# A change to a kernel

A Trainium2 kernel in raw Bass. Each change is traced through the code before it is run; then its result is given, and at the end why.

## The inputs

The reference program's inputs, by name, type and shape:

~~~text
x: float32 [4096, 128]
adj: float32 [4096, 4096]
L0_gnn_x2: float32 [4096, 128]
L0_gnn_eps1: float32 [1]
L0_gnn_eps2: float32 [1]
L0_gnn_W1: float32 [3, 128, 128]
L0_gnn_b1: float32 [3, 128]
L0_gnn_W2: float32 [3, 128, 128]
L0_gnn_b2: float32 [3, 128]
L0_gnn_Wm: float32 [128, 256]
L0_gnn_bm: float32 [128]
L1_gnn_W: float32 [128, 128]
L1_gnn_b: float32 [128]
~~~

## The kernel

This version passes the check below. Parts that the changes do not touch are left out, as marked.

~~~python
from contextlib import ExitStack
import concourse.bass as bass
from concourse import mybir
F32 = mybir.dt.float32
F32R = mybir.dt.float32r
ALU = mybir.AluOpType
ACT = mybir.ActivationFunctionType
P = 128
N = 4096
QUARTERS = 4
QW = N // QUARTERS
KB = QW // P
HB = KB // 2
JB = N // P
PAIRS = JB // 2
CW = 512
CH = QW // CW
M = 2 * CH
LAYERS = 3
RAW = 4
RAW2 = 4
SPLIT = 4
SPLIT2 = SPLIT + 2
LN_EPS = 1e-5
LAST = QUARTERS - 1
QUADS = tuple((0, 1, LAST * 2 + c) + tuple(m for m in range(2, JB // 4) if m != LAST * 2 + c) for c in range(CH))
HALF_UNITS = JB // CH
TW = CW // 2
TAIL = ((0, 4), (4, 6), (6, 8))
TINY = 1.1754944e-38
W1_AT = 0
W2_AT = W1_AT + LAYERS * P
WM_AT = W2_AT + LAYERS * P
WO_AT = WM_AT + 2 * P
BM_AT = WO_AT + P
BO_AT = BM_AT + P
B1_AT = BO_AT + P
B2_AT = B1_AT + LAYERS
EPS_AT = B2_AT + LAYERS
PARAMS = EPS_AT + 2
PE_DENSE = ({3: 0, 5: 1, 8: 2}, {1: 0, 3: 1, 5: 2})
PE_MERGE = (10, 7)
PE_PROJECT = 1
PE_WARM = 8
AHEAD_OF_PE = (SPLIT, SPLIT2)
ACT_EVACUATE = (2, 4)
ACT_RELU = tuple({k + ahead: l for k, l in plan.items()} for plan, ahead in zip(PE_DENSE, AHEAD_OF_PE))
DVE_RESIDUAL = tuple(k + ahead for k, ahead in zip(PE_MERGE, AHEAD_OF_PE))
STATISTICS = (2, 4)
TB = 32
GROUPS = P // TB
DVE_AGGREGATE = tuple(k + 1 + KB // s for k, s in zip(DVE_RESIDUAL, STATISTICS))
DVE_TURN = (5, 4)
DVE_BASE = 10
DVE_BASE_LAST = 20
DVE_LAST_BIAS = 30
DVE_SHIFT = tuple(k + 2 for k in DVE_AGGREGATE)
ACT_NORM = (22, 20)
ACT_COPY_AY = 3
DVE_MAKE_Y = (KB + 4, 2 * KB + 4, 3 * KB + 4, 22)
NORM_BLOCKS = (2, 4)
ACT_ROUND_Y = tuple(k + 1 for k in DVE_MAKE_Y)
DVE_SPLIT_Y = tuple(k + 2 for k in DVE_MAKE_Y)
AHEAD = 3
AHEAD2 = 5
DVE_RESIDUAL2 = PE_PROJECT + SPLIT2
DVE_STATISTICS2 = DVE_RESIDUAL2 + KB
ACT_SQUARES = DVE_STATISTICS2 + 1
DVE_VARIANCE2 = ACT_SQUARES + KB
DVE_SHIFT2 = DVE_VARIANCE2 + 2
ACT_NORM2 = DVE_SHIFT2 + 1
X_PIECES = [(0, 0, 2), (0, 2, 4), (0, 4, KB), (1, 0, KB), (2, 0, KB), (3, 0, KB)]
X_PIECE_AT = {KB * q + k: i for i, (q, k, _) in enumerate(X_PIECES)}
X_PIECE_START = [2 * P * P * sum(k1 - k0 for _, k0, k1 in X_PIECES[:i]) for i in range(len(X_PIECES))]
X_AFTER = {1: 1, 3: 2, 7: 3, 12: 4, 20: 5}
def build(nc, a_t, head, early, x12, params, out):
    with ExitStack() as ctx:
        def sb(name, shape, dt=F32):
            return ctx.enter_context(nc.sbuf_tensor(name, shape, dt))
        def sem(name):
            return ctx.enter_context(nc.semaphore(name))
        x1hi = sb("x1hi", [P, QUARTERS, QW], F32R)
        x1lo = sb("x1lo", [P, QUARTERS, QW], F32R)
        with ExitStack() as first_use:
            x2s = first_use.enter_context(nc.sbuf_tensor("x2s", [P, QUARTERS, 2, QW], F32R))
            hlo = first_use.enter_context(nc.sbuf_tensor("hlo", [P, M, CW], F32R))
# ... lines 87 to 89 left out
        with ExitStack() as first_layer:
            rowsum = first_layer.enter_context(nc.sbuf_tensor("rowsum", [P, QW], F32))
            turned = first_layer.enter_context(nc.sbuf_tensor("turned", [P, QW], F32))
        alo_extra = sb("alo_extra", [P, SPLIT2 - SPLIT, QW], F32R)
        x2hi, x2lo = x2s[:, :, 0, :], x2s[:, :, 1, :]
        xn = sb("xn", [P, QUARTERS, QW])
# ... lines 96 to 117 left out
        rstd = sb("rstd", [P, KB])
        nshift = sb("nshift", [P, KB])
        zsum = sb("zsum", [P, KB])
        nmean = sb("nmean", [P, KB])
        squares = sb("squares", [P, KB])
        degc = sb("degc", [P, KB])
        degpos = sb("degpos", [P, KB])
        degpow = sb("degpow", [P, KB])
        dall = sb("dall", [P, QUARTERS, KB])
        ps = [ctx.enter_context(nc.psum_tensor(f"ps{i}", [P, CW], F32)) for i in range(M)]
        pd = ctx.enter_context(nc.psum_tensor("pd", [P, M, CW], F32))
        merged = pd[:, 0:2, :].rearrange("p c (k d) -> p (c k) d", d=P)
        merged_last = lambda k: pd[:, 1 + k // TAIL[2][0], (k % 4) * P:(k % 4 + 1) * P] if k >= HB else merged[:, k, :]
        totals = pd[:, 2, 0:QW // TB]
        params_in = sem("params_in")
        x_in = [sem(f"x_in{i}") for i in range(len(X_PIECES))]
        half_in = [sem(f"half_in{c}") for c in range(CH)]
        even_in = [None] + [sem(f"even_in{p}") for p in range(1, RAW)]
        raw_in = [sem(f"raw_in{i}") for i in range(RAW)]
        raw2_in = [sem(f"raw2_in{i}") for i in range(RAW2)]
        unit_in = [sem(f"unit_in{i}") for i in range(RAW + RAW2)]
        x_hi = sem("x_hi")
        x_split = sem("x_split")
        hi_ready = sem("hi_ready")
        lo_ready = sem("lo_ready")
# ... lines 143 to 160 left out
        z_ready = sem("z_ready")
# ... lines 162 to 169 left out
        xn_ready = sem("xn_ready")
# ... lines 171 to 174 left out
        base_ready = sem("base_ready")
# ... lines 176 to 179 left out
        project_done = sem("project_done")
        out_ready = sem("out_ready")
# ... lines 182 to 184 left out
        ay_added = sem("ay_added")
# ... lines 186 to 192 left out
        def x_piece(i):
            _, k0, k1 = X_PIECES[i]
            at = X_PIECE_START[i]
            return x12[at:at + P * 2 * (k1 - k0) * P].rearrange("(p t w) -> p t w", p=P, t=2)
        def wait(eng, s, value):
            if not isinstance(value, int) or value > 0:
                eng.wait_ge(s, value)
# ... lines 200 to 202 left out
        def raw_tile(layer, n):
            p = n // 2
            if layer == 0:
                return raw[:, p % RAW, n % 2, :]
            p %= RAW + RAW2
            return raw[:, p, n % 2, :] if p < RAW else raw2[:, p - RAW, n % 2, :]
        def wait_raw1(eng, q, n):
            s, turn = n // 2 % (RAW + RAW2), n // 2 // (RAW + RAW2)
            per_quarter = 16 * PAIRS // (RAW + RAW2)
            if s < RAW:
                eng.wait_ge(raw_in[s], q * per_quarter + 16 * (QUARTERS * PAIRS // RAW + turn + 1))
            else:
                eng.wait_ge(raw2_in[s - RAW], q * per_quarter + 16 * (turn + 1))
        def unit(n):
            c, i = n // HALF_UNITS, n % HALF_UNITS
            return c, 4 * QUADS[c][i // 2] + 2 * (i % 2)
        def wait_unit(eng, n):
            s, turn = n // 2 % (RAW + RAW2), n // 2 // (RAW + RAW2)
            if n % 2 == 0:
                eng.wait_ge(unit_in[s], 16 * (turn + 1))
            else:
                wait_raw1(eng, LAST, n)
        def squares_of(n):
            c, j = unit(n)
            k = j - LAST * KB - c * KB // CH
            return [t * CW + (k + t) * P for t in range(2)] if 0 <= k < KB // CH else []
        def identities_last(n):
            return LAST * KB + sum(len(squares_of(i)) for i in range(n + 1))
        def slot(layer, q, n):
            return (q * JB + n) % SPLIT2 if layer == 1 else n % SPLIT
        def ring_hi(layer, q, n):
            i = slot(layer, q, n)
            if i >= SPLIT:
                m = 2 * (i - SPLIT)
                return hhi[:, m:m + 2, :].rearrange("p m w -> p (m w)")
            return ahi[:, i, :]
        def ring_lo(layer, q, n):
            i = slot(layer, q, n)
            return alo_extra[:, i - SPLIT, :] if i >= SPLIT else alo[:, i, :]
        def used_ahead(layer, q, n):
            at = q * JB + (layer * QUARTERS * JB + n + 1)
            if layer == 1 and q * JB + n >= SPLIT:
                return at - SPLIT2 if q * JB + n >= SPLIT2 else 0
            return at - SPLIT
        def identities(q, n):
            return q * KB + min(max(n - q * KB + 1, 0), KB)
        def bias_rows(at):
            return par[:, at:at + P].rearrange("p (o d) -> p o d", o=1).to_broadcast([P, KB, P])
        def quarter(t, q):
            if isinstance(q, int):
                return t[:, q, :].rearrange("p (k d) -> p k d", d=P)
            return t[:, bass.ds(q, 1), :].rearrange("p o (k d) -> p (o k) d", d=P)
        block = ctx.enter_context(nc.Block())
        @block.sync
        def _(sp):
            def load_x(i):
                q, k0, k1 = X_PIECES[i]
                if q == 2:
                    sp.wait_ge(x_split, 2 * 3)
                if q == 3:
                    sp.wait_ge(x_split, 2 * 4)
                place = 2 * (q % 2)
                sp.dma_start(xn[:, place:place + 2, k0 * P:k1 * P], x_piece(i)).then_inc(x_in[i], 16)
            for c in range(CH):
                sp.dma_start(raw[:, 0, 0, c * CW:(c + 1) * CW], head[c]).then_inc(half_in[c], 16)
            sp.dma_start(raw[:, 0, 1], early[0]).then_inc(raw_in[0], 16)
            load_x(1)
# ... lines 270 to 275 left out
            def load(dst, p):
                src = a_t[p] if isinstance(p, int) else a_t[bass.ds(p, 1)].rearrange("o p t i -> (o p) t i")
                return sp.dma_start(dst, src)
            def load0(g, s):
                sp.wait_ge(raw_used, g * RAW + (s + 1 - RAW))
                load(raw[:, s], g * RAW + s).then_inc(raw_in[s], 16)
            def load2(g):
                sp.wait_ge(block_used, (QUARTERS - 1) * JB + (g + 1) * KB)
                load(raw2[:, g], RAW + g).then_inc(raw2_in[g], 16)
# ... lines 285 to 309 left out
            for m in range(PAIRS):
# ... lines 311 to 314 left out
                for r, done in enumerate((unit_in[s], landed)):
                    sp.dma_start(dst[:, r, :].rearrange("p (t w) -> p t w", w=CW),
                                 a_t[pair + r][:, :, c * CW:(c + 1) * CW]).then_inc(done, 16)
            for g, (k0, k1) in enumerate(TAIL):
                sp.wait_ge(tail_ready[g], 1)
                sp.dma_start(out[LAST][:, k0 * P:k1 * P], outn[:, k0 * P:k1 * P]).then_inc(tail_written, 16)
            sp.wait_ge(tail_written, 16 * len(TAIL))
        @block.tensor
        def _(pe):
            def products(q, layer, n, stationary, first_wait):
# ... lines 325 to 334 left out
                if not first:
                    wait(pe, hi_ready, at)
                lo_seen = False
                for b, c, k in order:
                    if k == 1 and not lo_seen and not first:
                        wait(pe, lo_ready, at)
                        lo_seen = True
                    whi, wlo = stationary[b]
# ... lines 343 to 356 left out
                mm.then_inc(block_used, 1)
            def dense(q, l, plan):
                for m in range(M):
                    if plan == 0:
# ... lines 361 to 370 left out
            def merge(q):
                wait(pe, h_ready, q * (4 * M) + 4 * M)
                wait(pe, partial_ready, q + 1)
                pe.matmul(totals, same_place[:, :], partial[:, :], start=True, stop=True, skip_group_check=True)
                for k in range(KB):
                    for b in range(2):
                        mm = pe.matmul(merged[:, k, :], h[:, CH * b + k // 4, (k % 4) * P:(k % 4 + 1) * P],
                                       par[:, WM_AT + b * P:WM_AT + (b + 1) * P],
                                       start=(k % 4 == 0 and b == 0), stop=(k % 4 == 3 and b == 1),
                                       skip_group_check=True)
                mm.then_inc(merge_done, 1)
            def mlp_step(q, n, plan):
                if n in PE_DENSE[plan]:
                    if n == min(PE_DENSE[plan]):
                        wait(pe, raw_used, q * PAIRS + PAIRS)
                        wait(pe, z_ready, q)
                        wait(pe, deg_ready, 2 * q)
                    dense(q, PE_DENSE[plan][n], plan)
                if n == PE_MERGE[plan]:
                    merge(q)
            def layer0_quarter(q, before):
                def empty(bank):
                    if before is not None:
                        wait(pe, h_ready, before * (4 * M) + (bank + 1))
                for n in range(JB):
                    if before is None and n in X_PIECE_AT:
                        pe.wait_ge(x_split, 2 * X_PIECE_AT[n] + (2 if n else 1))
                    products(q, 0, n, ((x1hi, x1lo), (x2hi, x2lo)), empty)
                    if before is not None:
                        mlp_step(before, n, 0)
            def project(q, chunks=CH, blocks=range(KB)):
                wait(pe, ay_copied, q * CH + chunks)
                pe.wait_ge(z_ready, q + QUARTERS)
                for k in blocks:
                    to, first = (merged_last(k), blocks[0]) if q is LAST else (merged[:, k, :], k - k % 4)
                    mm = pe.matmul(to, h[:, k // 4, (k % 4) * P:(k % 4 + 1) * P],
                                   par[:, WO_AT:WO_AT + P], start=(k == first),
                                   stop=(k % 4 == 3 or k == blocks[-1]), skip_group_check=True)
                mm.then_inc(project_done, 1)
            def unit_products(n, cols, open_bank, bank, opens, closes):
                c, j = unit(n)
                hi, lo = ring_hi(1, LAST, n), ring_lo(1, LAST, n)
                for t in range(2):
                    at = slice(t * CW + cols.start, t * CW + cols.stop)
                    for k, (w, a) in enumerate(((x1hi, hi), (x1lo, hi), (x1hi, lo))):
                        if open_bank and t == 0 and k == 2:
                            pe.wait_ge(lo_ready, (QUARTERS + LAST) * JB + n + 1)
                        mm = pe.matmul(bank, block_of(w, j + t), a[:, at], start=(n == opens and t == 0 and k == 0),
                                       stop=(n == closes and t == 1 and k == 2), skip_group_check=True)
                return mm
            def last_quarter():
                for n in range(JB - SPLIT):
                    c = n // HALF_UNITS
                    pe.wait_ge(hi_ready, (QUARTERS + LAST) * JB + n + 1)
                    if n % HALF_UNITS == 0:
                        pe.wait_ge(ay_copied, (LAST - 1) * CH + c + 1)
                    mm = unit_products(n, slice(0, CW), True, ps[c][:, :], c * HALF_UNITS, (c + 1) * HALF_UNITS - 1)
                    mm.then_inc(block_used, 1)
                    if n == PE_PROJECT:
                        project(LAST - 1)
                    if n == HALF_UNITS + PE_PROJECT + 1:
                        project(LAST, 1, range(KB // CH))
                for half in range(2):
                    for n in range(JB - SPLIT, JB):
                        if half == 0:
                            pe.wait_ge(hi_ready, (QUARTERS + LAST) * JB + n + 1)
                        mm = unit_products(n, slice(half * TW, (half + 1) * TW), half == 0, ps[1 + half][:, 0:TW],
                                           (None, JB - SPLIT)[half], JB - 1)
                        if half:
                            mm.then_inc(block_used, 1)
                            if n == JB - SPLIT + 1:
                                project(LAST, 2, range(*TAIL[1]))
                    if half == 0:
                        mm.then_inc(ay_done, 1)
            def layer1_quarter(q, before):
                def empty(bank):
                    if before is None:
                        wait(pe, h_ready, (QUARTERS - 1) * 4 * M + bank + 1)
                    else:
                        wait(pe, ay_copied, before * CH + (bank + 1))
                for n in range(JB):
                    if before is None and n % KB == 0:
                        pe.wait_ge(y_ready, n // KB + 1)
                    products(q, 1, n, ((x1hi, x1lo),), empty)
                    if before is None:
                        mlp_step(QUARTERS - 1, n, 1)
                    elif n == PE_PROJECT:
                        project(before)
            pe.wait_ge(warm_ready, 1)
            for k in range(PE_WARM):
                pe.matmul(pd[:, 3, 0:P], identity[:, :], identity[:, :], start=True, stop=True)
            layer0_quarter(0, None)
            pe.wait_ge(const_ready, 2 + GROUPS)
            pe.wait_ge(params_in, 16)
            pe.wait_ge(wlo_ready, 1)
            with pe.Fori(1, QUARTERS) as q:
                layer0_quarter(q, q - 1)
            layer1_quarter(0, None)
            for q in range(1, QUARTERS - 1):
                layer1_quarter(q, q - 1)
            last_quarter()
            pe.wait_ge(ay_added, 1)
            project(LAST, 3, range(*TAIL[2]))
        @block.scalar
        def _(act):
            def round_x(i, pair=(0, 1)):
                q, k0, k1 = X_PIECES[i]
                act.wait_ge(x_in[i], 16)
                for b in pair:
                    act.activation(x_hi_parts[b][:, q, k0 * P:k1 * P], xn[:, 2 * (q % 2) + b, k0 * P:k1 * P],
                                   ACT.Copy).then_inc(x_hi, 1)
            def round_a(q, layer, n):
                p = n // 2
                if layer == 0:
                    start = isinstance(q, int) and q == 0 and p < RAW
                    if start and n == 0:
                        for c in range(CH):
                            act.wait_ge(half_in[c], 16)
                            act.activation(ahi[:, 0, c * CW:(c + 1) * CW], raw[:, 0, 0, c * CW:(c + 1) * CW],
                                           ACT.Copy).then_inc((hi_half, hi_ready)[c], 1)
                            if c == 0:
                                round_x(0, (1,))
                        return
                    if start and n % 2 == 0:
                        act.wait_ge(even_in[p], 16)
                    elif n % 2 == 0 or start:
# ... lines 497 to 509 left out
            def round_h(q, l, m):
                wait(act, h_ready, q * (4 * M) + (M * l + m + 1))
                act.activation(hhi[:, m, :], h[:, m, :], ACT.Copy).then_inc(hhi_ready, 1)
            def evacuate(q):
                for m in range(M):
                    if m < M - 1:
                        wait(act, ax_done, q * (M - 1) + (m + 1))
                    else:
                        wait(act, block_used, q * JB + JB)
                    act.activation(h[:, m, :], ps[m][:, :], ACT.Identity,
                                   scale=gain[:, m // CH:m // CH + 1]).then_inc(h_ready, 1)
            def relu(q, l, plan):
                for m in range(M):
                    wait(act, dense_done, q * (LAYERS * M) + (M * l + m + 1))
                    at = (B1_AT, B2_AT)[m // CH] + l
                    act.activation(h[:, m, :], pd[:, m, :], ACT.Relu,
                                   bias=par[:, at:at + 1]).then_inc(h_ready, 1)
                    if plan == 0 and l < LAYERS - 1:
                        round_h(q, l + 1, m)
            def normalise(done, dst, ready, blocks):
                wait(act, norm_ready, done)
                for k in blocks:
                    i = act.activation(dst(k), z[:, k, :], ACT.Identity,
                                       scale=rstd[:, k:k + 1], bias=nshift[:, k:k + 1])
                    if k % HB == HB - 1:
                        i.then_inc(ready, 1)
            def mlp_step(q, n, plan):
                if n == ACT_EVACUATE[plan]:
                    evacuate(q)
                if plan == 0 and n in (ACT_EVACUATE[0] + 1, ACT_EVACUATE[0] + 2):
                    for m in range(CH):
                        round_h(q, 0, CH * (n - ACT_EVACUATE[0] - 1) + m)
                if n in ACT_RELU[plan]:
                    relu(q, ACT_RELU[plan][n], plan)
                at, size = ACT_NORM[plan], NORM_BLOCKS[plan]
                if at <= n < at + KB // size:
                    if isinstance(q, int):
                        to = lambda k: xn[:, q, k * P:(k + 1) * P]
                    else:
                        to = lambda k: xn[:, bass.ds(q, 1), k * P:(k + 1) * P].rearrange("p o d -> p (o d)")
                    normalise(q + 1, to, xn_ready, range(size * (n - at), size * (n - at + 1)))
            def round_y(g):
                act.wait_ge(yt_ready, g + 1)
                act.wait_ge(block_used, (QUARTERS - 1) * JB + KB * (g + 1))
                act.activation(x1hi[:, g, :], yt[:, :, :].rearrange("p k d -> p (k d)"),
                               ACT.Copy).then_inc(yhi_ready, 1)
            def copy_ay(q):
                for c in range(CH):
                    if c < CH - 1:
                        wait(act, ay_done, q * (CH - 1) + (c + 1))
                    else:
                        wait(act, block_used, q * JB + (QUARTERS * JB + JB))
                    act.activation(h[:, c, :], ps[c][:, :], ACT.Copy).then_inc(ay_copied, 1)
            def square(q, blocks):
                if blocks[0] == 0:
                    wait(act, nmean_ready, q + 1)
                    wait(act, out_written, q * 16)
                for k in blocks:
                    act.activation(outn[:, k * P:(k + 1) * P], z[:, k, :], ACT.Square, bias=nmean[:, k:k + 1],
                                   accum_out=squares[:, k:k + 1]).then_inc(squares_ready, 1)
            to_outn = lambda k: outn[:, k * P:(k + 1) * P]
            def finish(q, k):
                if k == 0:
                    wait(act, out_written, q * 16)
                normalise(q + (QUARTERS + 1), to_outn, out_ready, (k, k + 1))
            def store(q):
                wait(act, out_ready, q * 2 + 2)
                act.dma_start(out[q], outn[:, :]).then_inc(out_written, 16)
            def layer0_quarter(q, before):
                for n in range(JB):
                    round_a(q, 0, n)
                    if before is not None:
                        mlp_step(before, n, 0)
                    elif n in X_AFTER:
                        round_x(X_AFTER[n])
                    if q is QUARTERS - 1 and n in ACT_ROUND_Y[:QUARTERS - 1]:
                        round_y(ACT_ROUND_Y.index(n))
            def layer1_quarter(q, before):
                for n in range(JB):
                    round_a(q, 1, n)
                    if before is None:
                        mlp_step(QUARTERS - 1, n, 1)
                        if n == ACT_ROUND_Y[QUARTERS - 1]:
                            round_y(QUARTERS - 1)
                    else:
                        if n == ACT_COPY_AY:
                            copy_ay(before)
                        if ACT_SQUARES <= n < ACT_SQUARES + KB:
                            square(before, (n - ACT_SQUARES,))
                        if ACT_NORM2 <= n < ACT_NORM2 + KB // 2:
                            finish(before, 2 * (n - ACT_NORM2))
                        if n == ACT_NORM2 + KB // 2:
                            store(before)
                        if q == LAST and n == HALF_UNITS + SPLIT2 - 1:
                            act.wait_ge(block_used, (QUARTERS + LAST) * JB + HALF_UNITS)
                            act.activation(h[:, 0, :], ps[0][:, :], ACT.Copy).then_inc(ay_copied, 1)
            _, k0, k1 = X_PIECES[0]
            act.dma_start(xn[:, 0:2, k0 * P:k1 * P], x_piece(0)).then_inc(x_in[0], 16)
            round_x(0, (0,))
            layer0_quarter(0, None)
# ... lines 610 to 618 left out
            act.wait_ge(ay_done, LAST + 1)
            act.activation(h[:, 1, 0:TW], ps[1][:, 0:TW], ACT.Copy).then_inc(ay_copied, 1)
            act.activation(h[:, 1, TW:CW], ps[1][:, TW:CW], ACT.Copy).then_inc(ay_copied, 1)
            act.wait_ge(out_written, 16 * LAST)
            for g in range(2):
# ... lines 624 to 629 left out
        def _(dve):
            def split_x(i, pair=(0, 1)):
                q, k0, k1 = X_PIECES[i]
                for b in pair:
                    dve.wait_ge(x_hi, 2 * i + b + 1)
                    dve.tensor_tensor(x_lo_parts[b][:, q, k0 * P:k1 * P], xn[:, 2 * (q % 2) + b, k0 * P:k1 * P],
                                      as_f32(x_hi_parts[b][:, q, k0 * P:k1 * P]), ALU.subtract).then_inc(x_split, 1)
            def split_a(q, layer, n):
                if layer == 0 and n == 0 and isinstance(q, int) and q == 0:
                    for c in range(CH):
                        dve.wait_ge((hi_half, hi_ready)[c], 1)
                        dve.tensor_tensor(alo[:, 0, c * CW:(c + 1) * CW], raw[:, 0, 0, c * CW:(c + 1) * CW],
                                          as_f32(ahi[:, 0, c * CW:(c + 1) * CW]),
                                          ALU.subtract).then_inc((lo_half, lo_ready)[c], 1)
                        if c == 0:
                            split_x(0, (1,))
                    return
                wait(dve, hi_ready, q * JB + (layer * QUARTERS * JB + n + 1))
                dve.tensor_tensor(ring_lo(layer, q, n), raw_tile(layer, n),
                                  as_f32(ring_hi(layer, q, n)), ALU.subtract).then_inc(lo_ready, 1)
            def sum_rows(q, n):
                tile = raw_tile(0, n)
                if n == 1:
                    wait(dve, raw_used, q * PAIRS)
                    dve.tensor_tensor(rowsum[:, :], raw[:, 0, 0, :], tile, ALU.add).then_inc(raw_used, 1)
                elif n % 2 == 0 and n:
                    wait(dve, raw_used, q * PAIRS + n // 2)
                    dve.tensor_tensor(rowsum[:, :], rowsum[:, :], tile, ALU.add).then_inc(rowsum_step, 1)
                elif n % 2:
                    wait(dve, rowsum_step, q * (PAIRS - 1) + n // 2)
                    to = rowsum_all if n == JB - 1 else rowsum
                    dve.tensor_tensor(to[:, :], rowsum[:, :], tile, ALU.add).then_inc(raw_used, 1)
            def split_h(q, l, m):
                wait(dve, hhi_ready, q * (LAYERS * M) + (M * l + m + 1))
                dve.tensor_tensor(hlo[:, m, :], h[:, m, :], as_f32(hhi[:, m, :]),
                                  ALU.subtract).then_inc(hlo_ready, 1)
            def residual_base(q):
                dve.tensor_tensor(xb[:, :, :], as_f32(quarter(x1hi, q)), as_f32(quarter(x1lo, q)),
                                  ALU.add).then_inc(xb_step, 1)
            def residual_bias(q):
                wait(dve, xb_step, q + 1)
                dve.tensor_tensor(xb[:, :, :], xb[:, :, :], bias_rows(BM_AT), ALU.add).then_inc(xb_ready, 1)
            def residual(q):
                wait(dve, merge_done, q + 1)
                wait(dve, xb_ready, q + 1)
                wait(dve, xn_ready, q * 2)
                dve.tensor_tensor(z[:, :, :], merged, xb[:, :, :], ALU.add).then_inc(z_ready, 1)
            def turn_rowsums(q):
                wait(dve, raw_used, q * PAIRS + PAIRS)
                dve.transpose((outn if q is LAST else turned)[:, :], rowsum_all[:, :]).then_inc(turned_ready, 1)
            def add_turned(q):
                wait(dve, turned_ready, q + 1)
                lines = (outn if q is LAST else turned)[:, :].rearrange("p (b r) -> p b r", r=TB)
                dve.tensor_reduce(partial[:, :], lines,
                                  mybir.AxisListType.X, ALU.add).then_inc(partial_ready, 1)
            def degrees(q):
                dve.tensor_tensor(own[:, :], totals, my_group[:, :], ALU.mult).then_inc(own_ready, 1)
                wait(dve, own_ready, q + 1)
                dve.tensor_reduce(degree[:, :], own[:, :].rearrange("p (k g) -> p k g", g=GROUPS),
                                  mybir.AxisListType.X, ALU.add).then_inc(degree_ready, 1)
                wait(dve, degree_ready, q + 1)
                dve.tensor_scalar(degc[:, :], degree[:, :], 1.0, TINY, ALU.add, ALU.max).then_inc(deg_ready, 1)
                dve.tensor_scalar(degpos[:, :], degree[:, :], 1.0, 0.0, ALU.add, ALU.is_gt).then_inc(deg_ready, 1)
            def degree_factors(q):
                wait(dve, degpow_ready, q + 1)
                wait(dve, deg_ready, q * 2 + 2)
                to = dall[:, q, :] if isinstance(q, int) else dall[:, bass.ds(q, 1), :].rearrange("p o k -> p (o k)")
                dve.tensor_tensor(to, degpow[:, :], degpos[:, :], ALU.mult).then_inc(d_ready, 1)
            def statistics(done, blocks):
                if blocks[0] == 0:
                    wait(dve, z_ready, done)
                for i in blocks:
                    dve.bn_stats(stats[:, i, :], z[:, i, :]).then_inc(stats_step, 1)
            def statistics_taken(done):
                wait(dve, stats_step, done)
            def aggregate(blocks=range(KB), last=None):
                for k in blocks:
                    i = dve.bn_aggr(mv[:, k, :], stats[:, k, :])
                    if k == (blocks[-1] if last is None else last):
                        i.then_inc(stats_ready, 1)
            def variances(aggregated, r=slice(0, KB)):
                wait(dve, stats_ready, aggregated)
                dve.tensor_scalar(vareps[:, r], mv[:, r, 1], LN_EPS, None, ALU.add).then_inc(var_ready, 1)
            def shifts(done, r=slice(0, KB)):
                wait(dve, rstd_ready, done)
                dve.scalar_tensor_tensor(out=nshift[:, r], in0=mv[:, r, 0], scalar=-1.0, in1=rstd[:, r],
                                         op0=ALU.mult, op1=ALU.mult).then_inc(norm_ready, 1)
            def mlp_step(q, n, plan):
                if plan == 0:
                    if n in (ACT_EVACUATE[0] + 1, ACT_EVACUATE[0] + 2):
                        for m in range(CH):
                            split_h(q, 0, CH * (n - ACT_EVACUATE[0] - 1) + m)
                    if n in ACT_RELU[0] and ACT_RELU[0][n] < LAYERS - 1:
                        for m in range(M):
                            split_h(q, ACT_RELU[0][n] + 1, m)
                if n == DVE_TURN[plan]:
                    turn_rowsums(q)
                if n == DVE_TURN[plan] + 1:
                    add_turned(q)
                if plan == 0 and n == DVE_BASE:
                    residual_base(q)
                if plan == 0 and n == DVE_BASE + 1:
                    residual_bias(q)
                at, size = DVE_RESIDUAL[plan] + 1, STATISTICS[plan]
                if n == at - 1:
                    residual(q)
                if n == at:
                    degrees(q)
                if at <= n < at + KB // size:
                    statistics(q + 1, range(size * (n - at), size * (n - at + 1)))
                if n == DVE_AGGREGATE[plan]:
                    aggregate()
                    variances(q + 1)
                if n == DVE_SHIFT[plan]:
                    shifts(q + 1)
                    degree_factors(q)
            def make_y(g):
                dve.wait_ge(xn_ready, 2 * (g + 1))
                dve.wait_ge(d_ready, g + 1)
                if g:
                    dve.wait_ge(yhi_ready, g)
                else:
                    dve.wait_ge(dense_done, (QUARTERS - 1) * LAYERS * M)
                d = dall[:, g, :].rearrange("p (k o) -> p k o", o=1).to_broadcast([P, KB, P])
                dve.tensor_tensor(yt[:, :, :], quarter(xn, g), d, ALU.mult).then_inc(yt_ready, 1)
            def split_y(g):
                dve.wait_ge(yhi_ready, g + 1)
                dve.tensor_tensor(quarter(x1lo, g), yt[:, :, :], as_f32(quarter(x1hi, g)),
                                  ALU.subtract).then_inc(y_ready, 1)
            def second_base(g):
                dve.tensor_tensor(quarter(xn, g), quarter(xn, g), bias_rows(BO_AT), ALU.add).then_inc(base_ready, 1)
            def y_step(n, quarters):
                for g in quarters:
                    if n == DVE_MAKE_Y[g]:
                        make_y(g)
                    if n == DVE_SPLIT_Y[g]:
                        split_y(g)
                    if n == (DVE_SPLIT_Y[g] if g < QUARTERS - 1 else DVE_LAST_BIAS):
                        second_base(g)
            def add_identity(q, n):
                wait_raw1(dve, q, n)
                k = n % KB
                square = raw_tile(1, n)[:, k * P:(k + 1) * P]
                dve.tensor_tensor(square, square, identity[:, :], ALU.add).then_inc(identity_added, 1)
            def add_identities_last(n):
                wait_unit(dve, n)
                for at in squares_of(n):
                    square = raw_tile(1, n)[:, at:at + P]
                    dve.tensor_tensor(square, square, identity[:, :], ALU.add).then_inc(identity_added, 1)
            def residual2(q, half, blocks, whole, first=0):
                if blocks[0] == first:
                    dve.wait_ge(project_done, q + (1 + half))
                    dve.wait_ge(base_ready, q + 1)
                    dve.wait_ge(xn_ready, 2 * QUARTERS)
                    wait(dve, out_ready, q * 2)
                for k in blocks:
                    source = merged_last(k) if q is LAST else merged[:, k, :]
                    i = dve.scalar_tensor_tensor(out=z[:, k, :], in0=source, scalar=dall[:, q, k:k + 1],
                                                 in1=xn[:, q, k * P:(k + 1) * P], op0=ALU.mult, op1=ALU.add,
                                                 accum_out=zsum[:, k:k + 1])
                    if k == whole:
                        i.then_inc(z_ready, 1)
            def finish_step(q, n):
                if 0 <= n - DVE_RESIDUAL2 < KB:
                    k = n - DVE_RESIDUAL2
                    residual2(q, 0, (k,), KB - 1)
                if n == DVE_STATISTICS2:
                    wait(dve, z_ready, q + (QUARTERS + 1))
                    dve.tensor_scalar(nmean[:, :], zsum[:, :], -1.0 / P, None, ALU.mult).then_inc(nmean_ready, 1)
                if n == DVE_VARIANCE2:
                    wait(dve, squares_ready, (q + 1) * KB)
                    dve.tensor_scalar(vareps[:, :], squares[:, :], 1.0 / P, LN_EPS,
                                      ALU.mult, ALU.add).then_inc(var_ready, 1)
                if n == DVE_SHIFT2:
                    wait(dve, rstd_ready, q + (QUARTERS + 1))
                    wait(dve, nmean_ready, q + 1)
                    dve.tensor_tensor(nshift[:, :], nmean[:, :], rstd[:, :], ALU.mult).then_inc(norm_ready, 1)
            def layer0_quarter(q, before):
                for n in range(JB):
                    if before is not None and n == DVE_AGGREGATE[0]:
                        statistics_taken(before * KB + KB)
                    split_a(q, 0, n)
                    sum_rows(q, n)
                    if before is not None:
                        mlp_step(before, n, 0)
                    elif n in X_AFTER:
                        split_x(X_AFTER[n])
                    if q is QUARTERS - 1:
                        if n == DVE_BASE_LAST:
                            residual_base(q)
                        if n == DVE_BASE_LAST + 1:
                            residual_bias(q)
                        y_step(n, range(QUARTERS - 1))
                        if n + AHEAD >= JB:
                            add_identity(0, n + AHEAD - JB)
            def layer1_quarter(q, before):
                for n in range(JB):
                    if before is None and n == DVE_AGGREGATE[1]:
                        statistics_taken(QUARTERS * KB)
                    split_a(q, 1, n)
                    if before is None:
                        mlp_step(QUARTERS - 1, n, 1)
                        y_step(n, (QUARTERS - 1,))
                    else:
                        finish_step(before, n)
                    if q == LAST:
                        for i in range(0 if n == 0 else n + AHEAD2, min(n + AHEAD2 + 1, JB)):
                            if squares_of(i):
                                add_identities_last(i)
                    elif q == 0:
                        if n + AHEAD < KB:
                            add_identity(q, n + AHEAD)
                    elif (n + AHEAD2) // KB == q:
                        add_identity(q, n + AHEAD2)
            split_x(0, (0,))
            layer0_quarter(0, None)
            dve.wait_ge(const_ready, 2 + GROUPS)
            dve.wait_ge(params_in, 16)
            dve.tensor_scalar(gain[:, :], par[:, EPS_AT:EPS_AT + 2], 1.0, 1.0, ALU.add, ALU.add).then_inc(gain_ready, 1)
            dve.wait_ge(whi_ready, 1)
            dve.tensor_tensor(wlo[:, :], par[:, 0:WM_AT], as_f32(whi[:, :]), ALU.subtract).then_inc(wlo_ready, 1)
            with dve.Fori(1, QUARTERS - 1) as q:
                layer0_quarter(q, q - 1)
            layer0_quarter(QUARTERS - 1, QUARTERS - 2)
            layer1_quarter(0, None)
            for q in range(1, QUARTERS):
                layer1_quarter(q, q - 1)
            for g, (k0, k1) in enumerate(TAIL):
                if g == 2:
                    dve.wait_ge(ay_copied, LAST * CH + 3)
                    dve.wait_ge(block_used, 2 * QUARTERS * JB)
                    dve.tensor_tensor(h[:, 1, TW:CW], ps[2][:, 0:TW], h[:, 1, TW:CW], ALU.add).then_inc(ay_added, 1)
                residual2(LAST, g, range(k0, k1), k1 - 1, k0)
                if g == 2:
                    shifts(2 * QUARTERS + 1, slice(*TAIL[1]))
                dve.wait_ge(z_ready, QUARTERS + LAST + 1 + g)
                for k in range(k0, k1):
                    dve.bn_stats(stats[:, k, :], z[:, k, :]).then_inc(stats_step, 1)
                statistics_taken(QUARTERS * KB + k1)
                aggregate(range(k0, k1))
                variances(QUARTERS + 1 + g, slice(k0, k1))
                if g == 1:
                    shifts(2 * QUARTERS, slice(*TAIL[0]))
            dve.wait_ge(rstd_ready, 2 * QUARTERS + 2)
            dve.wait_ge(out_written, 16 * LAST)
            for k in range(*TAIL[2]):
                i = dve.tensor_scalar(outn[:, k * P:(k + 1) * P], z[:, k, :], mv[:, k, 0:1], rstd[:, k:k + 1],
                                      ALU.subtract, ALU.mult)
            i.then_inc(tail_ready[2], 1)
        @block.gpsimd
        def _(pool):
            def degree_power(q):
                wait(pool, deg_ready, q * 2 + 2)
                pool.tensor_tensor(degpow[:, :], degc[:, :], halves[:, :], ALU.pow).then_inc(degpow_ready, 1)
            def norm_power(done, r=slice(0, KB)):
                wait(pool, var_ready, done)
                pool.tensor_tensor(rstd[:, r], vareps[:, r], halves[:, r], ALU.pow).then_inc(rstd_ready, 1)
            pool.memset(identity[:, :], 0.0).then_inc(const_step, 1)
            pool.wait_ge(const_step, 1)
            pool.affine_select(out=identity[:, :], in_=identity[:, :], compare_op=ALU.not_equal, fill=1.0,
                               base=0, pattern=[[-1, P]], channel_multiplier=1).then_inc(warm_ready, 1)
            pool.wait_ge(warm_ready, 1)
            pool.memset(halves[:, :], -0.5).then_inc(const_ready, 2)
            pool.memset(same_place[:, :], 0.0).then_inc(const_step, 1)
            pool.memset(my_group[:, :], 0.0).then_inc(const_step, 1)
            pool.wait_ge(const_step, 3)
            place = same_place[:, :].rearrange("p (g c) -> p g c", c=TB)
            for g in range(GROUPS):
                pool.affine_select(out=place, in_=place, compare_op=ALU.not_equal, fill=1.0, base=-TB * g,
                                   pattern=[[0, GROUPS], [-1, TB]], channel_multiplier=1).then_inc(const_step, 1)
                pool.wait_ge(const_step, g + 4)
            of_group = my_group[:, :].rearrange("p (k g) -> p k g", g=GROUPS)
            for g in range(GROUPS):
                pool.memset(of_group[g * TB:(g + 1) * TB, :, g], 1.0).then_inc(const_ready, 1)
            pool.wait_ge(const_ready, 2 + GROUPS)
            with pool.Fori(0, QUARTERS) as q:
                degree_power(q)
                norm_power(q + 1)
            for q in range(QUARTERS - 1):
                norm_power(q + QUARTERS + 1)
            for g, (k0, k1) in enumerate(TAIL):
                norm_power(2 * QUARTERS + g, slice(k0, k1))
_OUT = (N, P)
def kernel(**inputs):
    import numpy as np
    import concourse.bacc as bacc
    from concourse.bass_utils import run_bass_kernel_spmd
    x = {k: np.asarray(v) for k, v in inputs.items()}
    a = x["adj"].reshape(QUARTERS, P, KB, QUARTERS, P, KB // 2, 2)
    a_t = np.ascontiguousarray(a.transpose(0, 3, 5, 4, 6, 2, 1)).reshape(QUARTERS * PAIRS, P, 2, QW)
    def layers(w):
        return w.transpose(2, 0, 1).reshape(P, LAYERS * P)
    rows = lambda v: np.broadcast_to(v.reshape(1, -1), (P, v.size))
    params = np.ascontiguousarray(np.concatenate([
        layers(x["L0_gnn_W1"]), layers(x["L0_gnn_W2"]),
# ... lines 925 to 927 left out
    ], axis=1))
    head = np.ascontiguousarray(a_t[0][:, 0].reshape(P, CH, CW).transpose(1, 0, 2))
    early = np.ascontiguousarray(a_t[:RAW].transpose(0, 2, 1, 3).reshape(2 * RAW, P, QW)[1:])
    x12 = np.stack([x["x"].reshape(QUARTERS, P, QW), x["L0_gnn_x2"].reshape(QUARTERS, P, QW)], axis=2)
# ... lines 932 to 939 left out
    aps = [nc.dram_tensor(k, v.shape, F32, kind="ExternalInput").ap() for k, v in arrays.items()]
    out = nc.dram_tensor("out", (QUARTERS, P, QW), F32, kind="ExternalOutput").ap()
# ... lines 942 to 945 left out
~~~

## The check

Each version is built for the chip and then run in the instruction-level simulator with its race detector on. The run must end, and the outputs must be finite and agree with the reference within bounds. A version can fail by a data race, a semaphore race, a deadlock, NaN or inf, wrong values, a read of memory that it has not written, or a refusal by the build. The simulator fills memory that was never written with NaN and refuses most reads of bytes that still belong to an earlier tile.

## Change 1, to the kernel above

~~~diff
--- before.py
+++ after.py
@@ -38,29 +38,30 @@
 B2_AT = B1_AT + LAYERS
 EPS_AT = B2_AT + LAYERS
 PARAMS = EPS_AT + 2
-PE_DENSE = ({3: 0, 5: 1, 8: 2}, {1: 0, 3: 1, 5: 2})
-PE_MERGE = (10, 7)
+PE_DENSE = ({3: 0, 5: 1, 8: 2}, {1: 0, 2: 1, 3: 2})
+PE_MERGE = (10, 4)
 PE_PROJECT = 1
 PE_WARM = 8
 AHEAD_OF_PE = (SPLIT, SPLIT2)
-ACT_EVACUATE = (2, 4)
+ACT_EVACUATE = (2, 2)
 ACT_RELU = tuple({k + ahead: l for k, l in plan.items()} for plan, ahead in zip(PE_DENSE, AHEAD_OF_PE))
 DVE_RESIDUAL = tuple(k + ahead for k, ahead in zip(PE_MERGE, AHEAD_OF_PE))
-STATISTICS = (2, 4)
+STATISTICS = (2, KB)
 TB = 32
 GROUPS = P // TB
-DVE_AGGREGATE = tuple(k + 1 + KB // s for k, s in zip(DVE_RESIDUAL, STATISTICS))
+DVE_AGGREGATE = (DVE_RESIDUAL[0] + 1 + KB // STATISTICS[0], DVE_RESIDUAL[1])
+DVE_DEGREES = tuple(k + 1 for k in DVE_RESIDUAL)
 DVE_TURN = (5, 4)
 DVE_BASE = 10
 DVE_BASE_LAST = 20
-DVE_LAST_BIAS = 30
 DVE_SHIFT = tuple(k + 2 for k in DVE_AGGREGATE)
-ACT_NORM = (22, 20)
+ACT_NORM = (22, 14)
 ACT_COPY_AY = 3
-DVE_MAKE_Y = (KB + 4, 2 * KB + 4, 3 * KB + 4, 22)
-NORM_BLOCKS = (2, 4)
+DVE_MAKE_Y = (KB + 4, 2 * KB + 4, 3 * KB + 3, 18)
+NORM_BLOCKS = (2, 2)
 ACT_ROUND_Y = tuple(k + 1 for k in DVE_MAKE_Y)
 DVE_SPLIT_Y = tuple(k + 2 for k in DVE_MAKE_Y)
+DVE_SECOND_BASE = DVE_SPLIT_Y[:2] + (24, 26)
 AHEAD = 3
 AHEAD2 = 5
 DVE_RESIDUAL2 = PE_PROJECT + SPLIT2
@@ -402,7 +403,7 @@
                 wait(pe, ay_copied, q * CH + chunks)
                 pe.wait_ge(z_ready, q + QUARTERS)
                 for k in blocks:
-                    to, first = (merged_last(k), blocks[0]) if q is LAST else (merged[:, k, :], k - k % 4)
+                    to, first = (merged_last(k), blocks[0] if k < TAIL[2][0] else TAIL[2][0]) if q is LAST else (merged[:, k, :], k - k % 4)
                     mm = pe.matmul(to, h[:, k // 4, (k % 4) * P:(k % 4 + 1) * P],
                                    par[:, WO_AT:WO_AT + P], start=(k == first),
                                    stop=(k % 4 == 3 or k == blocks[-1]), skip_group_check=True)
@@ -438,7 +439,7 @@
                                            (None, JB - SPLIT)[half], JB - 1)
                         if half:
                             mm.then_inc(block_used, 1)
-                            if n == JB - SPLIT + 1:
+                            if n == JB - SPLIT:
                                 project(LAST, 2, range(*TAIL[1]))
                     if half == 0:
                         mm.then_inc(ay_done, 1)
@@ -469,8 +470,9 @@
             for q in range(1, QUARTERS - 1):
                 layer1_quarter(q, q - 1)
             last_quarter()
-            pe.wait_ge(ay_added, 1)
-            project(LAST, 3, range(*TAIL[2]))
+            for i, k in enumerate(range(*TAIL[2])):
+                pe.wait_ge(ay_added, i + 1)
+                project(LAST, 3, (k,))
         @block.scalar
         def _(act):
             def round_x(i, pair=(0, 1)):
@@ -733,10 +735,13 @@
                 at, size = DVE_RESIDUAL[plan] + 1, STATISTICS[plan]
                 if n == at - 1:
                     residual(q)
-                if n == at:
+                if n == DVE_DEGREES[plan]:
                     degrees(q)
-                if at <= n < at + KB // size:
+                if plan == 0 and at <= n < at + KB // size:
                     statistics(q + 1, range(size * (n - at), size * (n - at + 1)))
+                if plan == 1 and n == at - 1:
+                    statistics(q + 1, range(KB))
+                    statistics_taken((q + 1) * KB)
                 if n == DVE_AGGREGATE[plan]:
                     aggregate()
                     variances(q + 1)
@@ -764,7 +769,7 @@
                         make_y(g)
                     if n == DVE_SPLIT_Y[g]:
                         split_y(g)
-                    if n == (DVE_SPLIT_Y[g] if g < QUARTERS - 1 else DVE_LAST_BIAS):
+                    if g < 2 and n == DVE_SECOND_BASE[g]:
                         second_base(g)
             def add_identity(q, n):
                 wait_raw1(dve, q, n)
@@ -776,23 +781,20 @@
                 for at in squares_of(n):
                     square = raw_tile(1, n)[:, at:at + P]
                     dve.tensor_tensor(square, square, identity[:, :], ALU.add).then_inc(identity_added, 1)
-            def residual2(q, half, blocks, whole, first=0):
-                if blocks[0] == first:
-                    dve.wait_ge(project_done, q + (1 + half))
+            def residual2(q, k):
+                if k == 0:
+                    dve.wait_ge(project_done, q + 1)
                     dve.wait_ge(base_ready, q + 1)
                     dve.wait_ge(xn_ready, 2 * QUARTERS)
                     wait(dve, out_ready, q * 2)
-                for k in blocks:
-                    source = merged_last(k) if q is LAST else merged[:, k, :]
-                    i = dve.scalar_tensor_tensor(out=z[:, k, :], in0=source, scalar=dall[:, q, k:k + 1],
-                                                 in1=xn[:, q, k * P:(k + 1) * P], op0=ALU.mult, op1=ALU.add,
-                                                 accum_out=zsum[:, k:k + 1])
-                    if k == whole:
-                        i.then_inc(z_ready, 1)
+                i = dve.scalar_tensor_tensor(out=z[:, k, :], in0=merged[:, k, :], scalar=dall[:, q, k:k + 1],
+                                             in1=xn[:, q, k * P:(k + 1) * P], op0=ALU.mult, op1=ALU.add,
+                                             accum_out=zsum[:, k:k + 1])
+                if k == KB - 1:
+                    i.then_inc(z_ready, 1)
             def finish_step(q, n):
                 if 0 <= n - DVE_RESIDUAL2 < KB:
-                    k = n - DVE_RESIDUAL2
-                    residual2(q, 0, (k,), KB - 1)
+                    residual2(q, n - DVE_RESIDUAL2)
                 if n == DVE_STATISTICS2:
                     wait(dve, z_ready, q + (QUARTERS + 1))
                     dve.tensor_scalar(nmean[:, :], zsum[:, :], -1.0 / P, None, ALU.mult).then_inc(nmean_ready, 1)
@@ -824,14 +826,14 @@
                             add_identity(0, n + AHEAD - JB)
             def layer1_quarter(q, before):
                 for n in range(JB):
-                    if before is None and n == DVE_AGGREGATE[1]:
-                        statistics_taken(QUARTERS * KB)
                     split_a(q, 1, n)
                     if before is None:
                         mlp_step(QUARTERS - 1, n, 1)
                         y_step(n, (QUARTERS - 1,))
                     else:
                         finish_step(before, n)
+                    if q == 1 and n in DVE_SECOND_BASE[2:]:
+                        second_base(DVE_SECOND_BASE.index(n))
                     if q == LAST:
                         for i in range(0 if n == 0 else n + AHEAD2, min(n + AHEAD2 + 1, JB)):
                             if squares_of(i):
@@ -854,14 +856,24 @@
             layer1_quarter(0, None)
             for q in range(1, QUARTERS):
                 layer1_quarter(q, q - 1)
+            dve.wait_ge(base_ready, QUARTERS)
+            dve.wait_ge(xn_ready, 2 * QUARTERS)
+            dve.wait_ge(out_ready, LAST * 2)
             for g, (k0, k1) in enumerate(TAIL):
                 if g == 2:
                     dve.wait_ge(ay_copied, LAST * CH + 3)
                     dve.wait_ge(block_used, 2 * QUARTERS * JB)
-                    dve.tensor_tensor(h[:, 1, TW:CW], ps[2][:, 0:TW], h[:, 1, TW:CW], ALU.add).then_inc(ay_added, 1)
-                residual2(LAST, g, range(k0, k1), k1 - 1, k0)
-                if g == 2:
+                    for k in range(k0, k1):
+                        at = (k - HB) * P
+                        dve.tensor_tensor(h[:, 1, at:at + P], ps[2][:, at - TW:at - TW + P], h[:, 1, at:at + P],
+                                          ALU.add).then_inc(ay_added, 1)
                     shifts(2 * QUARTERS + 1, slice(*TAIL[1]))
+                for k in range(k0, k1):
+                    if k == k0 or g == 2:
+                        dve.wait_ge(project_done, LAST + 1 + g + (k - k0))
+                    i = dve.scalar_tensor_tensor(out=z[:, k, :], in0=merged_last(k), scalar=dall[:, LAST, k:k + 1],
+                                                 in1=xn[:, LAST, k * P:(k + 1) * P], op0=ALU.mult, op1=ALU.add)
+                i.then_inc(z_ready, 1)
                 dve.wait_ge(z_ready, QUARTERS + LAST + 1 + g)
                 for k in range(k0, k1):
                     dve.bn_stats(stats[:, k, :], z[:, k, :]).then_inc(stats_step, 1)
@@ -902,9 +914,11 @@
             for g in range(GROUPS):
                 pool.memset(of_group[g * TB:(g + 1) * TB, :, g], 1.0).then_inc(const_ready, 1)
             pool.wait_ge(const_ready, 2 + GROUPS)
-            with pool.Fori(0, QUARTERS) as q:
+            with pool.Fori(0, QUARTERS - 1) as q:
                 degree_power(q)
                 norm_power(q + 1)
+            norm_power(QUARTERS)
+            degree_power(QUARTERS - 1)
             for q in range(QUARTERS - 1):
                 norm_power(q + QUARTERS + 1)
             for g, (k0, k1) in enumerate(TAIL):
~~~

### Trace

1. Hunks in order.
- Constants: plan 1 gets `PE_DENSE` {1,2,3}, `PE_MERGE` 4, `ACT_EVACUATE` 2, `ACT_RELU` {7,8,9}, `DVE_RESIDUAL` 10, `DVE_AGGREGATE` 10, `DVE_DEGREES` 11, `DVE_SHIFT` 12, `ACT_NORM` 14 to 17. `DVE_MAKE_Y` = (12,20,27,18), round (13,21,28,19), split (14,22,29,20), `DVE_SECOND_BASE` = (14,22,24,26).
- `project`: `first` changes for LAST, k ≥ 6.
- `project(LAST, 2, ...)` moves to n = 28.
- The tail project splits into k = 6 and k = 7, each with its own `ay_added` wait.
- DVE `mlp_step`: plan 1 statistics at n = 10.
- `y_step`: `second_base` only for g < 2.
- `residual2`: one block, q < LAST.
- DVE `layer1_quarter`: `statistics_taken` removed; `second_base(2)`, `second_base(3)` at q = 1.
- DVE tail: hoisted waits, `ay_added` per block, `project_done` per block, `pd` read.
- Pool: for quarter 3, `norm_power` precedes `degree_power`.

2. Plan 1 schedule: does it form a cycle? PE at step n needs `hi_ready` and `lo_ready` for n only. The wait in `round_a` on `block_used` is left out; `used_ahead(1,0,n)` gives 128+n+1−4 for n < 4, 0 for n = 4, 5, and 128+n−5 for n ≥ 6.
- PE n=1 dense 0 needs evacuation. ACT evacuates after `round_a(2)`, which needs count 127, met inside layer 0. The `empty` wait `h_ready >= 48+bank+1` at PE n=0 is served by the same evacuation.
- ACT n=7: `round_a` needs 130 (PE n=1 products), then relu 0. PE n=2 dense 1, ACT n=8 relu 1 (131), PE n=3 dense 2, ACT n=9 relu 2 (132), PE n=4 merge waits `h_ready >= 64`, reached by relu 2.
- `partial_ready` comes at DVE n=5, which needs `round_a(5)`, free of PE.
- DVE n=10: `split_a` needs `round_a(10)`, count 133, the products of PE n=4, issued before merge. Then `residual(3)` waits `merge_done >= 4`.
The chain runs forward. The lines of `dense` for plan 1 are left out.

3. Statistics for plan 1. At n=10: `residual`, `statistics(4, range(8))` waits `z_ready >= 4`, `statistics_taken(32)`; three quarters gave 24, plus 8 is 32. `aggregate` and `variances(4)` follow, with `stats_ready >= 4`. The removed wait is replaced in place.

4. Pool order. `norm_power(4)` waits `var_ready >= 4` (DVE n=10). `degree_power(3)` waits `deg_ready >= 8` (DVE n=11, `degrees`). DVE n=12 waits `rstd_ready >= 4` and `degpow_ready >= 4`. The new pool order matches DVE order. `degrees(3)` reads `totals` after the `merge_done` wait in `residual`. The write of `degc` for quarter 3 follows DVE's `degpow_ready >= 3` wait, so the earlier pool read has ended.

5. Y chain. `make_y(2)` at layer 0 quarter 3, n=27, waits `xn_ready >= 6`; ACT normalises quarter 2 at n=22 to 25. Met. `round_y(2)` at ACT n=28 waits `block_used >= 96+24 = 120`, PE n=23, whose inputs precede it. For g=3: ACT normalise n=14 to 17 increments `xn_ready` at k=3 and k=7, giving 8; `make_y(3)` at 18, `round_y(3)` at 19 needs 128, `split_y(3)` at 20, PE waits `y_ready >= 4` at n=24. Does the relu move clash with `yt` possibly sharing bytes? The allocation lines 87 to 89 are left out.

6. `second_base(2)` and `(3)` at q=1, n=24 and 26. They rewrite `xn[:, 2]` and `xn[:, 3]`, last read by `make_y`; `split_y` waited `yhi_ready`, which follows `yt_ready`, so those reads are complete. The ACT writes are covered by `xn_ready` waits in `make_y`. `base_ready` order is 0, 1, 2, 3. `residual2(0)` at q=1 n=7 needs 1, `residual2(1)` needs 2, `residual2(2)` at q=3 needs 3, the tail needs 4. All are DVE's own earlier increments.

7. `project(LAST, 2, range(4,6))` at n=28 of half 1. It waits `ay_copied >= 8`: `copy_ay` gives 6, the `ps[0]` copy 7, the `ps[1][:, 0:TW]` copy 8, which needs `ay_done` from the end of half 0. ACT lines 610 to 618 are left out. The target is `pd[:, 1, 0:256]`, a different bank from `ps[2]`, so the open group there keeps its bits. DVE g=0 reads bank 0 of `pd` only. No fault appears in the printed lines.

8. Tail banks. `merged_last(k)` = `pd[:, 1 + k // 6, (k % 4)*P : ...]`. For k=6: `pd[:, 2, 256:384]`. For k=7: `pd[:, 2, 384:512]`. `pd` is [128, 4, 512] fp32, so index 2 is one 2 KiB bank and both blocks share it on all 128 partitions. Accumulation: `first` = 6, so k=6 starts and clears the bank's bits, and k=7 with `start=False` overwrites columns whose bits are clear. Values would be right.

9. Tail ordering, run by hand. `project_done` is 3 after q=0,1,2, then 4 (blocks 0 to 3), 5 (blocks 4, 5), 6 (k=6), 7 (k=7).
- DVE g=2: adds for k=6 (`at` = 256) and k=7 (`at` = 384), `ay_added` 1 then 2; then `shifts`.
- PE: `wait_ge(ay_added, 1)`, matmul k=6, increment to 6; `wait_ge(ay_added, 2)`, matmul k=7 into `pd[:, 2, 384:512]`, increment to 7.
- DVE k=6: `wait_ge(project_done, LAST + 1 + 2 + 0)` = 6, then `scalar_tensor_tensor` reads `pd[:, 2, 256:384]`.
- DVE k=7: waits 7.
Is the DVE read for k=6 ordered against the PE write for k=7? The PE matmul waits on `ay_added >= 2`, `ay_copied >= 9` and `z_ready >= 7`. `ay_added` is raised before the read is issued; `z_ready` reached 7 at `residual2(2, 7)`; neither follows the k=6 read. The DVE read waits only for 6, raised by the k=6 matmul, so it does not follow the k=7 matmul either. Before the change one increment on the last matmul covered both blocks. The Trainium skill, page "PSUM — Partial Sum Buffer", states that two engines on one bank and quadrant at once collide even at disjoint columns, and that PSUM has to be guarded by bank, not by address. The TensorE write and the VectorE read of bank `pd[:, 2]` are unordered: a bank conflict.

10. Remaining tail places. The `ps[2]` reads follow `block_used >= 256`; `h[:, 1, TW:CW]` follows `ay_copied >= 9`. PE's read of `h[:, 1, 256:384]` and DVE's write of `h[:, 1, 384:512]` are disjoint SBUF bytes. `shifts(9, ...)` needs `rstd_ready >= 9`, from `variances` of g=1, already issued. Dropping `accum_out` is harmless: the tail uses `bn_stats`, not `zsum`. Each instruction has one PSUM tensor input.

11. Weighing. Steps 2 to 7 close on printed lines, with some dependence on unseen waits in `round_a` and `dense`. Step 9 leaves a pair of accesses to one PSUM bank with no semaphore edge in either direction, on every schedule. The bytes are disjoint, so a pass remains possible if timing alone decides. The forecast is a data race in the tail: the k=7 matmul against the k=6 read of `pd[:, 2]`.

Verdict before the run: it fails with a data race (chance of passing: 17 in 100).

### Result

The version failed with a data race.

~~~text
PsumBankConflict: PSUM bank conflict (core 0): DVE READ(pd) and the earlier PE WRITE(pd) both use PSUM bank 6, partitions 0-31, and nothing orders them: the earlier instruction is PE instruction #2556 and engine DVE is only synchronized with PE instructions through #2555.
Prior Instruction I-2559 :  PE Matmult wait:S[z_ready]>=7 out=[dt.float32@pd_set+1408:[[2048, 128], [1, 128]]] in=[dt.float32@par_set+1024:[[1416, 128], [1, 128]], dt.float32@h_set+896:[[2048, 128], [1, 128]]] start_tensor_calc=False stop_tensor_calc=True tile_size=(128, 128) tile_position=(0, 0)  update:S[project_done]++1
Current Instruction I-4888 : DVE TensorScalarPtr wait:S[project_done]>=6 out=[dt.float32@z_set+768:[[1024, 128], [1, 128]]] in=[dt.float32@pd_set+1280:[[2048, 128], [1, 128]], dt.float32@dall_set+30:[[32, 128], [1, 1]], dt.float32@xn_set+3840:[[4096, 128], [1, 128]]] op0=AluOpType.mult reverse0=False op1=AluOpType.add reverse1=False apply_transpose=False is_tensor_scalar_addr=False is_scalar_tensor_tensor=True is_tensor_tensor_scan=False negate_second_output=False 
~~~

## Trying a fix

Step 9 found this: PE #2556 writes block 7 at `pd` offset 1408 while the DVE read at 1280 waits only for `project_done` 6, both in bank 6. Separate banks keep the per-block overlap that one later wait would lose; block 7 takes idle `pd[:, 3]` and needs its own start.

~~~diff
--- before.py
+++ after.py
@@ -129,5 +129,5 @@
         pd = ctx.enter_context(nc.psum_tensor("pd", [P, M, CW], F32))
         merged = pd[:, 0:2, :].rearrange("p c (k d) -> p (c k) d", d=P)
-        merged_last = lambda k: pd[:, 1 + k // TAIL[2][0], (k % 4) * P:(k % 4 + 1) * P] if k >= HB else merged[:, k, :]
+        merged_last = lambda k: pd[:, max(1, k - HB), (k % 4) * P:(k % 4 + 1) * P] if k >= HB else merged[:, k, :]
         totals = pd[:, 2, 0:QW // TB]
         params_in = sem("params_in")
@@ -404,5 +404,5 @@
                 pe.wait_ge(z_ready, q + QUARTERS)
                 for k in blocks:
-                    to, first = (merged_last(k), blocks[0] if k < TAIL[2][0] else TAIL[2][0]) if q is LAST else (merged[:, k, :], k - k % 4)
+                    to, first = (merged_last(k), blocks[0]) if q is LAST else (merged[:, k, :], k - k % 4)
                     mm = pe.matmul(to, h[:, k // 4, (k % 4) * P:(k % 4 + 1) * P],
                                    par[:, WO_AT:WO_AT + P], start=(k == first),
~~~

Blocks 4 and 5 stay in `pd[:, 1]`, block 6 in `pd[:, 2]`, and block 7 moves to `pd[:, 3]`, last read by the relu that the merge's `h_ready` wait covers. Each one-block call now has `start=True`, so block 7 overwrites instead of adding to old dense sums. No semaphore count or allocation changes. The remaining risk is a fault in the last few tail instructions, or a left-out use of the fourth bank, which seems unlikely. Chance of passing: 91 in 100.

The patched version passed the check.

The patched version passed, so the simulator finds no unordered conflict in this run; it was not run on a chip. The patch cures the fault: the two tail blocks no longer share a bank, and the per-block waits and early read stay. It gives up only the change's `first` expression and one more bank's room in the tail. That restored line was not run alone. The need for it follows from the rule for `start`: with the change's `first`, block 7 would have `start=False` in `pd[:, 3]`, where the dense matmuls left written-bits set, and would add to their old sums. The lines of `dense` are left out, so this rests on the relu's read of `pd[:, m, :]`. The printed lines show no other place to mend.

## Why change 1 failed

The deciding rule comes from the Trainium skill, "PSUM — Partial Sum Buffer": two engines on one bank and quadrant at the same time collide even at disjoint columns. A chip would be harmed when the two overlap: error status 1004 and mostly wrong data for the reader. Before the change, one `project_done` increment, on the last matmul of `range(*TAIL[2])`, came before both reads.

The trace in hindsight. The forecast was right. Step 9 decided it, with step 8's bank arithmetic. Steps 2, 5 and 7 rested on left-out lines of `round_a`, `dense`, the allocations and ACT lines 610 to 618. The patched version keeps all those moves, so these doubts close for the simulator check only. Step 11's doubt that timing alone might decide is settled: the message objects because nothing orders the two accesses. The trace named no second fault, and the run of the patched version showed none.

To carry over. When one matmul group's completion increment is split per block so that a reader starts early, work out the PSUM bank of each block: the early read must not share a bank and a 32-partition quadrant with a later matmul unless a semaphore orders them. A block moved to another bank needs its `start` flag checked again.
